# A change to a kernel

A Trainium2 kernel in raw Bass for eight cores. Each change is traced through the code before it is run; then its result is given, and at the end why.

## The inputs

From the reference program:

~~~python
kernel_name = 'mk_recurrent_d1_jaxref_1024_a8fac0'
~~~

The reference program's inputs, by name, type and shape, before any split over the cores:

~~~text
L0_attn_hidden_states: float32 [16, 2048, 1024]
L0_attn_x0_mu: float32 [1024]
L0_attn_x0_w: float32 [160, 1024]
L0_attn_x2_w: float32 [1024, 160]
L0_attn_x_bias: float32 [5, 1024]
L0_attn_r_w: float32 [512, 1024]
L0_attn_w_w1: float32 [64, 1024]
L0_attn_w_w2: float32 [512, 64]
L0_attn_w_b2: float32 [512]
L0_attn_k_w: float32 [512, 1024]
L0_attn_v_w: float32 [1024, 1024]
L0_attn_g_w: float32 [1024, 1024]
L0_attn_bonus: float32 [4, 128]
L0_attn_gn_w: float32 [1024]
L0_attn_gn_b: float32 [1024]
L0_attn_o_w: float32 [1024, 1024]
L0_ffn_w_gate: int32 [3072, 1024]
L0_ffn_w_up: int32 [3072, 1024]
L0_ffn_w_down: int32 [1024, 3072]
~~~

## The kernel

This version passes the check below. Parts that the changes do not touch are left out, as marked.

~~~python
import numpy as np
import concourse.bass as bass
import concourse.mybir as mybir
from concourse.bass_utils import run_bass_kernel_spmd
F32 = mybir.dt.float32
BF16 = mybir.dt.bfloat16
I32 = mybir.dt.int32
U8 = mybir.dt.uint8
AF = mybir.ActivationFunctionType
ALU = mybir.AluOpType
AX = mybir.AxisListType
B, L, D = 16, 2048, 1024
NCORES = 8
SPC = B // NCORES
T = 512
NMT = L // T
NST = T // 128
NC = D // 128
KD, VD, NH, DK, DV, CH = 512, 1024, 4, 128, 256, 32
GLR, LR, HHID = 64, 32, 3072
NHC = HHID // 128
EPS = 1e-5
INV127 = 1.0 / 127.0
NCH = T // CH
W33 = NCH * 33
def host_consts():
    t = np.arange(128)
    sel = np.tile((t[:, None] < t[None, :]).astype(np.uint8), (1, NH))
    sm = np.ones((128, NCH, 33), np.float32)
    sm[:, :, 0] = 0.0
    return {"c_ident": np.eye(128, dtype=np.float32), "c_sel": sel,
            "c_smask": sm.reshape(128, W33)}
IR, IW, IK, IV, IG = 0, 1, 2, 3, 4
X0_ORDER = [IW, IR, IK, IV, IG, IW, IW, IW]
def host_weights(inp):
    d = {}
    def lhsT_tiles(w):
        o, i = w.shape
        return np.ascontiguousarray(w.T.reshape(i // 128, 128, o).transpose(1, 0, 2))
    def halves(w):
        return np.stack([lhsT_tiles(w[0:512]), lhsT_tiles(w[512:1024])])
# ... lines 42 to 69 left out
    wd = np.asarray(inp["L0_ffn_w_down"])
    gu = np.stack([wg.reshape(NHC, 128, NC, 128).transpose(0, 3, 2, 1),
                   wu.reshape(NHC, 128, NC, 128).transpose(0, 3, 2, 1)], axis=2)
    d["w_gu"] = np.ascontiguousarray(gu)
    d["w_fd"] = np.ascontiguousarray(
        wd.T.reshape(NHC, 128, 2, 512).transpose(2, 1, 0, 3))
    return d
WSHAPES = {
# ... lines 78 to 83 left out
    "w_gnw": ([128, D], F32), "w_gnb": ([128, D], F32),
    "w_x0mu": ([128, NC], F32),
    "w_gu": ([NHC, 128, 2, NC, 128], I32), "w_fd": ([2, 128, NHC, 512], I32),
    "c_ident": ([128, 128], F32), "c_sel": ([128, NH * 128], U8),
    "c_smask": ([128, W33], F32),
}
N_MT = SPC * NMT
LAST = N_MT - 1
NGU = 4
RING = ["r", "k", "v0", "v1", "g0", "g1", "o0", "o1"]
LAST_CAST_GU = [3 if h < NGU else 2 + (h + h // 4) % 4 for h in range(NHC)]
LAST_CAST_RING = [3, 3, 3, 3, 4, 4, 1, 1]
LAST_CAST_WD = [[0, 0, 0, 0], [0, 0, 0, 0]]
LAST_CAST = 5
MIX_POS = {IW: 0, IR: 1, IK: 2, IV: 3, IG: 4}
XIN_SLOT = {IW: 0, IR: 1, IK: 0, IV: 1, IG: 0}
def tally(uses):
    casts = plain = kept = 0
    for i, last in uses:
        if i <= last:
            casts += 1
            kept += i == last
        else:
            plain += 1
    return casts, plain, kept
def gu_counts(it, hc):
    return tally([(i, LAST_CAST_GU[h]) for i in range(it + 1)
                  for h in range(hc % NGU, NHC, NGU) if (i, h) <= (it, hc)])
def ring_counts(it, j):
    return tally([(i, LAST_CAST_RING[h]) for i in range(it + 1)
                  for h in range(j % 4, 8, 4) if (i, h) <= (it, j)])
def wd_counts(it, half, g):
    return tally([(i, LAST_CAST_WD[h][g]) for i in range(it + 1)
                  for h in range(2) if (i, h) <= (it, half)])
def build_program():
    nc = bass.Bass("TRN2", target_bir_lowering=False)
    x_d = nc.dram_tensor("x", [SPC, L, D], F32, kind="ExternalInput").ap()
    out_d = nc.dram_tensor("out", [SPC, L, D], F32, kind="ExternalOutput").ap()
    wdr = {n: nc.dram_tensor(n, shp, dt, kind="ExternalInput").ap()
           for n, (shp, dt) in WSHAPES.items()}
    kept_gu = nc.dram_tensor("kept_gu", [NHC, 128, 2, NC, 128], BF16).ap()
    kept_ring = nc.dram_tensor("kept_ring", [8, 128, NC, 512], BF16).ap()
    kept_wd = nc.dram_tensor("kept_wd", [2, 4, 128, 6, 512], BF16).ap()
    ring_src = [wdr["w_r"], wdr["w_k"], wdr["w_v"][0], wdr["w_v"][1],
                wdr["w_g"][0], wdr["w_g"][1], wdr["w_o"][0], wdr["w_o"][1]]
    A = nc.alloc_sbuf_tensor
    sb_ring = A("sb_ring", [128, 4, NC, 512], BF16)
    sb_wx0 = A("sb_wx0", [128, NC, 256], BF16)
    sb_ww1 = A("sb_ww1", [128, NC, GLR], BF16)
# ... lines 133 to 141 left out
    sb_smask = A("sb_smask", [128, W33], BF16)
    sb_wd = A("sb_wd", [128, NHC, 512], BF16)
    sb_gu = A("sb_gu", [128, NGU, 2, NC, 128], BF16)
    sb_hall = A("sb_hall", [128, NHC, T], BF16)
    sb_xnT = A("sb_xnT", [128, NC, T], BF16)
    sb_dT = A("sb_dT", [128, NC, T], BF16)
# ... lines 148 to 204 left out
    PB = [nc.alloc_psum_tensor("PB%d" % i, [128, 512], F32) for i in range(8)]
    GB = [PB[0], PB[2]]
    UB = [PB[1], PB[3]]
    PM = PB[4:8]
# ... lines 209 to 214 left out
    sems = {}
    def S(name):
        if name not in sems:
            sems[name] = nc.alloc_semaphore(name)
        return sems[name]
    (d_id, d_cst, d_x0w, d_x2w, d_w2c, d_gn) = (
        S("d_" + n) for n in ("id", "cst", "x0w", "x2w", "w2c", "gn"))
    d_x = [S("d_x0"), S("d_x1")]
    d_res = [S("d_res%d" % t) for t in range(NST)]
    d_out = [S("d_out%d" % t) for t in range(NST)]
    d_gu = [S("d_gu%d" % i) for i in range(NGU)]
    d_ring = [S("d_ring%d" % i) for i in range(4)]
    d_wd = [S("d_wd%d" % i) for i in range(4)]
    l_gu = [S("l_gu%d" % i) for i in range(NGU)]
    l_ring = [S("l_ring%d" % i) for i in range(4)]
    l_wd = [S("l_wd%d" % i) for i in range(4)]
    k_gu = [S("k_gu%d" % i) for i in range(NGU)]
    k_ring = [S("k_ring%d" % i) for i in range(4)]
    k_wd = [S("k_wd%d" % i) for i in range(4)]
    (a_stat, a_x5, a_silu, a_h1, a_q, a_k, a_we, a_exE, a_exI, a_exS, a_dd,
     a_v, a_g, a_D, a_ksT, a_ogT) = (S("a_" + n) for n in (
         "stat", "x5", "silu", "h1", "q", "k", "we", "exE", "exI", "exS", "dd",
         "v", "g", "D", "ksT", "ogT"))
    (v_init, v_xnt, v_xnT, v_xin0, v_mx, v_xin, v_h, v_qk, v_dg, v_scan, v_suf,
     v_fac, v_S, v_o, v_sel, v_bn, v_og, v_sg, v_out) = (
         S("v_" + n) for n in (
             "init", "xnt", "xnT", "xin0", "mx", "xin", "h", "qk", "dg", "scan",
             "suf", "fac", "S", "o", "sel", "bn", "og", "sg", "out"))
    (t_xn, t_gu, t_x0, t_mx, t_w1, t_r, t_k, t_w2, t_dg, t_v, t_g, t_mt, t_ks,
     t_ow, t_wd, t_D, t_og, t_O) = (S("t_" + n) for n in (
         "xn", "gu", "x0", "mx", "w1", "r", "k", "w2", "dg", "v", "g", "mt",
         "ks", "ow", "wd", "D", "og", "O"))
# ... lines 247 to 254 left out
        def _(e):
            for s_ in all_sems[0::5]:
                e.sem_clear(s_)
        @pre.gpsimd
        def _(e):
            for s_ in all_sems[1::5]:
                e.sem_clear(s_)
        @pre.scalar
        def _(e):
            for s_ in all_sems[2::5]:
                e.sem_clear(s_)
        @pre.vector
        def _(e):
            for s_ in all_sems[3::5]:
                e.sem_clear(s_)
        @pre.tensor
        def _(e):
            for s_ in all_sems[4::5]:
                e.sem_clear(s_)
    def tok(it, t):
        s, m = divmod(it, NMT)
        return s, slice(m * T + t * 128, m * T + (t + 1) * 128)
    def out_banks(it, t):
        return PB[2:4] if it == LAST and t == 2 else P_o
    def d_unit(u):
        return (u % 4, u // 4)
    def sync_program(e):
        def load_x(it, j):
            n = 4 * it + j
            s, ts = tok(it, j)
            if it == 0:
                e.dma_start(x_first[j], x_d[s, ts, :]).then_inc(
                    d_x[j] if j < 2 else d_xp[j - 2], 16)
                return
            if j < 2:
                e.wait_ge(t_v, 8 * it)
            else:
                e.wait_ge(v_xnt, n - 1)
            e.dma_start(x_ln[j % 2], x_d[s, ts, :]).then_inc(d_x[j % 2], 16)
        def load_res(it, t):
            s, ts = tok(it, t)
            if t < 2:
                e.wait_ge(t_g, 8 * (it + 1))
            else:
                e.wait_ge(t_D, 8 * it + 5)
            e.dma_start(res[t], x_d[s, ts, :]).then_inc(d_res[t], 16)
        def store_out(it, t):
            s, ts = tok(it, t)
            e.wait_ge(v_out, 4 * it + t + 1)
            if it == LAST and t == 3:
                e.dma_start(out_d[s, ts, 0:512], res[t][:, 0:512]
                            ).then_inc(d_out[t], 16)
                e.wait_ge(v_out, 4 * it + t + 2)
                e.dma_start(out_d[s, ts, 512:1024], res[t][:, 512:1024]
                            ).then_inc(d_out[t], 16)
                return
            e.dma_start(out_d[s, ts, :], res[t]).then_inc(d_out[t], 16)
        def replicate_x5(it, n):
            if n == IG:
                e.wait_ge(t_mx, 10 * it + 2 * MIX_POS[IR] + 2)
            else:
                e.wait_ge(a_x5, it + 1)
            for j in range(4):
                e.dma_start(x5_rep[n][32 * j:32 * j + 32, :], x5_src[n]
                            ).then_inc(d_rep[n], 16)
        def keep_gu(it, hc):
            if it != LAST_CAST_GU[hc]:
                return
            e.wait_ge(d_gu[hc % NGU], 16 * gu_counts(it, hc)[0])
            e.dma_start(kept_gu[hc], sb_gu[:, hc % NGU]
                        ).then_inc(k_gu[hc % NGU], 16)
        def keep_ring(it, j):
            if it != LAST_CAST_RING[j]:
                return
            e.wait_ge(d_ring[j % 4], 32 * ring_counts(it, j)[0])
            e.dma_start(kept_ring[j], sb_ring[:, j % 4]
                        ).then_inc(k_ring[j % 4], 16)
        def keep_wd(it, half, g):
            if it != LAST_CAST_WD[half][g]:
                return
            e.wait_ge(d_wd[g], 32 * wd_counts(it, half, g)[0])
            e.dma_start(kept_wd[half, g], sb_wd[:, 6 * g:6 * g + 6, :]
                        ).then_inc(k_wd[g], 16)
        for j in range(NST):
            load_x(0, j)
        e.dma_start(sb_x0mu[:], wdr["w_x0mu"]).then_inc(d_cst, 16)
        e.dma_start(sb_xb[:], wdr["w_xb"]).then_inc(d_cst, 16)
        e.dma_start(sb_sel[:], wdr["c_sel"]).then_inc(d_cst, 16)
        for it in range(N_MT):
            nxt = it + 1 < N_MT
            keep_gu(it, 4)
            keep_gu(it, 5)
            replicate_x5(it, IR)
            replicate_x5(it, IK)
            replicate_x5(it, IV)
# ... lines 350 to 360 left out
            for hc in range(17, 22):
                keep_gu(it, hc)
            if nxt:
                load_x(it + 1, 0)
                load_x(it + 1, 1)
            keep_ring(it, 5)
            keep_gu(it, 22)
            keep_gu(it, 23)
            load_res(it, 0)
            load_res(it, 1)
            if nxt:
                load_x(it + 1, 2)
            for g in range(4):
                keep_wd(it, 0, g)
            if nxt:
                load_x(it + 1, 3)
            keep_ring(it, 6)
            keep_ring(it, 7)
            if nxt:
                for hc in range(4):
                    keep_gu(it + 1, hc)
            load_res(it, 2)
            load_res(it, 3)
            store_out(it, 0)
            for g in range(4):
                keep_wd(it, 1, g)
            store_out(it, 1)
            if nxt:
                keep_ring(it + 1, 0)
                keep_ring(it + 1, 1)
            store_out(it, 2)
            store_out(it, 3)
        for t in range(NST):
            e.wait_ge(d_out[t], 16 * (N_MT + t // 3))
    def pool_program(e):
        def cast_gu(it, hc):
            if it > LAST_CAST_GU[hc]:
                return
            n = it * NHC + hc
            sl = hc % NGU
            if n >= NGU:
                e.wait_ge(t_gu, n - NGU + 1)
                kept = gu_counts(*divmod(n - NGU, NHC))[2]
                if kept:
                    e.wait_ge(k_gu[sl], 16 * kept)
            e.dma_start(sb_gu[:, sl], wdr["w_gu"][hc],
                        max_dma_last_dim=8192).then_inc(d_gu[sl], 16)
        def cast_ring(it, j, p):
            if it > LAST_CAST_RING[j]:
                return
            sl = j % 4
            if p:
                e.dma_start(sb_ring[:, sl, 4:8], ring_src[j][:, 4:8],
                            max_dma_last_dim=8192).then_inc(d_ring[sl], 16)
                return
            if j < 2 and it:
                e.wait_ge(t_g, 8 * it - 4 + 4 * j)
            elif j < 4 and it:
                e.wait_ge(t_O, 4 * it)
            elif j == 4:
                e.wait_ge(t_r, it + 1)
            elif j == 5:
                e.wait_ge(t_k, it + 1)
            elif j >= 6:
                e.wait_ge(t_v, 8 * it + 4 * (j - 5))
            kept = ring_counts(it, j)[2] - (it == LAST_CAST_RING[j])
            if kept:
                e.wait_ge(k_ring[sl], 16 * kept)
            e.dma_start(sb_ring[:, sl, 0:4], ring_src[j][:, 0:4],
                        max_dma_last_dim=8192).then_inc(d_ring[sl], 16)
        def cast_wd(it, half, g, p):
            if it > LAST_CAST_WD[half][g]:
                return
            c0 = 6 * g + 3 * p
            if p:
                e.dma_start(sb_wd[:, c0:c0 + 3, :],
                            wdr["w_fd"][half, :, c0:c0 + 3, :],
                            max_dma_last_dim=8192).then_inc(d_wd[g], 16)
                return
            k = 2 * it + half
            if k:
                if g < 3:
                    e.wait_ge(t_wd, 3 * (k - 1) + g + 1)
                else:
                    e.wait_ge(t_D, 4 * k)
            kept = wd_counts(it, half, g)[2] - (it == LAST_CAST_WD[half][g])
            if kept:
                e.wait_ge(k_wd[g], 16 * kept)
            e.dma_start(sb_wd[:, c0:c0 + 3, :],
                        wdr["w_fd"][half, :, c0:c0 + 3, :],
                        max_dma_last_dim=8192).then_inc(d_wd[g], 16)
        def ln_rstd(it, j):
            n = 4 * it + j
            st = sb_ls[:, j, :]
            lr = sb_lr[:, j, :]
            if it == 0 and j % 2 == 0:
                e.wait_ge(v_lbn, j // 2 + 1)
                e.tensor_scalar(out=lr[:, 3:4], in0=lr[:, 1:2], scalar1=EPS,
                                scalar2=None, op0=ALU.add).then_inc(p_var, 1)
                e.wait_ge(p_var, n + 1)
                e.tensor_tensor(out=lr[:, 4:5], in0=lr[:, 3:4],
                                in1=sb_mh[:, 0:1], op=ALU.pow).then_inc(p_ln, 1)
                return
            stats = n - 1 if it else j // 2 + 1
            e.wait_ge(a_stat, stats)
            if it:
                e.wait_ge(v_xnt, n - 3)
            e.tensor_scalar(out=lr[:, 0:1], in0=st[:, 0:1], scalar1=1.0 / D,
                            scalar2=None, op0=ALU.mult)
            e.tensor_scalar(out=lr[:, 1:2], in0=st[:, 1:2], scalar1=1.0 / D,
                            scalar2=EPS, op0=ALU.mult, op1=ALU.add
                            ).then_inc(p_mean, 1)
            e.wait_ge(p_mean, stats)
            e.tensor_tensor(out=lr[:, 2:3], in0=lr[:, 0:1], in1=lr[:, 0:1],
                            op=ALU.mult).then_inc(p_msq, 1)
            e.wait_ge(p_msq, stats)
            e.tensor_tensor(out=lr[:, 3:4], in0=lr[:, 1:2], in1=lr[:, 2:3],
                            op=ALU.subtract).then_inc(p_var, 1)
            e.wait_ge(p_var, n + 1)
            e.tensor_tensor(out=lr[:, 4:5], in0=lr[:, 3:4], in1=sb_mh[:, 0:1],
                            op=ALU.pow).then_inc(p_ln, 1)
        def gn_rstd(it, t):
            n = 4 * it + t
            e.wait_ge(v_bn, n + 1)
            if n:
                e.wait_ge(v_og, n)
            e.tensor_scalar(out=sb_ve[:], in0=sb_mv[:, :, 1], scalar1=EPS,
                            scalar2=None, op0=ALU.add).then_inc(p_ve, 1)
            e.wait_ge(p_ve, n + 1)
            e.tensor_tensor(out=sb_rs[:], in0=sb_ve[:], in1=sb_mh[:],
                            op=ALU.pow).then_inc(p_gn, 1)
        e.memset(sb_mh[:], -0.5).then_inc(p_init, 1)
        e.dma_start(sb_id[:], wdr["c_ident"]).then_inc(d_id, 16)
        ln_rstd(0, 0)
        cast_gu(0, 0)
        cast_gu(0, 1)
        ln_rstd(0, 1)
        e.dma_start(sb_wx0[:], wdr["w_x0"]).then_inc(d_x0w, 16)
        ln_rstd(0, 2)
        e.dma_start(sb_wx2[:], wdr["w_x2"]).then_inc(d_x2w, 16)
        cast_gu(0, 2)
        ln_rstd(0, 3)
        e.dma_start(sb_ww1[:], wdr["w_w1"]).then_inc(d_x2w, 16)
        cast_gu(0, 3)
        cast_ring(0, 0, 0)
        cast_ring(0, 0, 1)
        cast_gu(0, 4)
        cast_gu(0, 5)
        e.dma_start(sb_ww2[:], wdr["w_w2"]).then_inc(d_w2c, 16)
        e.dma_start(sb_u[:], wdr["w_u"]).then_inc(d_w2c, 16)
        e.dma_start(sb_smask[:], wdr["c_smask"]).then_inc(d_w2c, 16)
        cast_gu(0, 6)
        cast_gu(0, 7)
# ... lines 514 to 523 left out
        cast_gu(0, 14)
        cast_ring(0, 3, 0)
        cast_gu(0, 15)
        cast_ring(0, 3, 1)
        cast_gu(0, 16)
        cast_ring(0, 4, 0)
        cast_gu(0, 17)
        cast_gu(0, 18)
        cast_ring(0, 4, 1)
        e.dma_start(sb_gnw[:], wdr["w_gnw"]).then_inc(d_gn, 16)
        e.dma_start(sb_gnb[:], wdr["w_gnb"]).then_inc(d_gn, 16)
        cast_gu(0, 19)
        cast_wd(0, 0, 0, 0)
        cast_gu(0, 20)
        cast_ring(0, 5, 0)
        cast_gu(0, 21)
        cast_gu(0, 22)
        cast_ring(0, 5, 1)
        cast_gu(0, 23)
        cast_wd(0, 0, 0, 1)
        for g in range(1, 4):
            cast_wd(0, 0, g, 0)
            cast_wd(0, 0, g, 1)
        for it in range(N_MT):
            nxt = it + 1 < N_MT
            if it:
                for hc in range(4, 8):
                    cast_gu(it, hc)
                for j in range(2, 6):
                    for p in range(2):
                        cast_ring(it, j, p)
                        cast_gu(it, 4 * j + 2 * p)
                        cast_gu(it, 4 * j + 2 * p + 1)
            else:
                for j in (6, 7):
                    cast_ring(0, j, 0)
                    cast_ring(0, j, 1)
            if it == 1:
                for j in (6, 7):
                    cast_ring(1, j, 0)
                    cast_ring(1, j, 1)
            if nxt:
                ln_rstd(it + 1, 0)
                if it:
                    for hc in range(4):
                        cast_gu(it + 1, hc)
            for t in range(NST):
                if nxt and t < 3:
                    ln_rstd(it + 1, t + 1)
                gn_rstd(it, t)
                if t == 1:
                    for g in range(4):
                        cast_wd(it, 1, g, 0)
                        cast_wd(it, 1, g, 1)
                if t == 2 and it == 0:
                    for hc in range(4):
                        cast_gu(1, hc)
                if t == 2 and nxt:
                    for j in (0, 1):
                        cast_ring(it + 1, j, 0)
                        cast_ring(it + 1, j, 1)
    def scalar_program(e):
        def load_gu(it, hc):
            if it >= N_MT or it <= LAST_CAST_GU[hc]:
                return
            sl = hc % NGU
            kept = gu_counts(it, hc)[2]
            if it <= LAST_CAST + 1:
                e.wait_ge(k_gu[sl], 16 * kept)
            e.dma_start(sb_gu[:, sl], kept_gu[hc]).then_inc(l_gu[sl], 16)
        def load_ring(it, j):
            if it >= N_MT or it <= LAST_CAST_RING[j]:
                return
            sl = j % 4
            kept = ring_counts(it, j)[2]
            if it <= LAST_CAST + 1:
                e.wait_ge(k_ring[sl], 16 * kept)
            e.dma_start(sb_ring[:, sl], kept_ring[j]).then_inc(l_ring[sl], 16)
        def load_wd(it, half, g):
            if it >= N_MT or it <= LAST_CAST_WD[half][g]:
                return
            k = 2 * it + half
            if g < 3:
                e.wait_ge(t_wd, 3 * (k - 1) + g + 1)
            if it <= LAST_CAST + 1:
                e.wait_ge(k_wd[g], 16 * wd_counts(it, half, g)[2])
            e.dma_start(sb_wd[:, 6 * g:6 * g + 6, :], kept_wd[half, g]
                        ).then_inc(l_wd[g], 16)
        def ln_stat(it, j):
            n = 4 * it + j
            if it:
                src = x_ln[j % 2]
                e.wait_ge(d_x[j % 2], 16 * (n // 2))
                e.wait_ge(p_ln, n - 3)
                e.wait_ge(v_h, NHC * it)
            else:
                src = x_first[j]
                e.wait_ge(d_x[1] if j == 1 else d_xp[1], 16)
            e.drain()
            e.activation(out=junk, in_=src, func=AF.Copy,
                         bias=0.0, scale=1.0, accum_out=sb_ls[:, j, 0:1])
            e.drain()
            e.activation(out=junk, in_=src, func=AF.Square,
                         accum_out=sb_ls[:, j, 1:2]).then_inc(a_stat, 1)
        def silu_gu(it, hc):
            p = hc % 2
            n = it * NHC + hc
            e.wait_ge(t_gu, n + 1)
            if n >= 2:
                e.wait_ge(v_h, n - 1)
            e.activation(out=sb_scr[:, p, :], in_=GB[p][:], func=AF.Silu,
                         bias=0.0, scale=INV127).then_inc(a_silu, 1)
            load_gu(*divmod(n + NGU, NHC))
        def silu_down(it, u):
            t, half = d_unit(u)
            e.wait_ge(t_D, 8 * it + u + 1)
            if u == 0 and it:
                e.wait_ge(v_sg, 4 * it)
            e.activation(out=gff[:, t * D + half * 512:t * D + half * 512 + 512],
                         in_=PB[u % 2][:], func=AF.Silu, bias=0.0, scale=INV127
                         ).then_inc(a_D, 1)
        def copy_ksT(it, t):
            e.wait_ge(t_ks, 4 * it + t + 1)
            e.activation(out=sb_ksT[:].rearrange("p h t -> p (h t)"),
                         in_=P_tr[:, 0:512], func=AF.Copy, bias=0.0, scale=1.0
                         ).then_inc(a_ksT, 1)
        def copy_ogT(it, t):
            n = 4 * it + t
            e.wait_ge(t_og, n + 1)
            if n:
                e.wait_ge(t_O, n)
            e.activation(out=sb_ogT[:].rearrange("p c t -> p (c t)"), in_=P_og,
                         func=AF.Copy, bias=0.0, scale=1.0).then_inc(a_ogT, 1)
# ... lines 657 to 697 left out
        silu_gu(0, 1)
        for it in range(N_MT):
            nxt = it + 1 < N_MT
            e.wait_ge(t_x0, it + 1)
            e.activation(out=sb_x5[:, 0, :], in_=PM[2][:], func=AF.Tanh)
# ... lines 703 to 736 left out
            for half in range(2):
                for t in range(NST):
                    e.wait_ge(t_v, 8 * it + 4 * half + t + 1)
                    if half == 0 and t == 0 and it:
                        e.wait_ge(v_o, 4 * it)
                    e.activation(out=sb_v[:, t, half * 512:half * 512 + 512],
# ... lines 743 to 748 left out
            for hc in range(19, 24):
                silu_gu(it, hc)
                if hc in (20, 22):
                    load_ring(it, hc // 2 - 4)
            if nxt:
                ln_stat(it + 1, 0)
            for half in range(2):
                if half == 1:
                    copy_ksT(it, 0)
                for t in range(NST):
                    e.wait_ge(t_g, 8 * it + 4 * half + t + 1)
                    e.activation(out=sb_gate[:, t, half * 512:half * 512 + 512],
                                 in_=PM[t][:], func=AF.Silu).then_inc(a_g, 1)
                load_ring(it + 1, half)
            for t in range(NST):
                if nxt and t < 3:
                    ln_stat(it + 1, t + 1)
                if t >= 2:
# ... lines 767 to 784 left out
    def vector_program(e):
        def make_h(it, hc):
            p = hc % 2
            n = it * NHC + hc
            e.wait_ge(a_silu, n + 1)
            if hc == 0 and it:
                e.wait_ge(t_D, 8 * it)
            e.scalar_tensor_tensor(out=sb_hall[:, hc, :], in0=UB[p][:],
                                   scalar=INV127, in1=sb_scr[:, p, :],
                                   op0=ALU.mult, op1=ALU.mult).then_inc(v_h, 1)
        def ln_xnt(it, j):
            n = 4 * it + j
            e.wait_ge(p_ln, n + 1)
            if n >= 2:
                e.wait_ge(t_xn, n - 1)
            e.tensor_scalar(out=xnt[j % 2],
                            in0=x_ln[j % 2] if it else x_first[j],
                            scalar1=sb_lr[:, j, 0:1], op0=ALU.subtract,
                            scalar2=sb_lr[:, j, 4:5], op1=ALU.mult
                            ).then_inc(v_xnt, 1)
        def copy_xnT(it, j):
            n = 4 * it + j
            e.wait_ge(t_xn, n + 1)
            if j == 0 and it:
                e.wait_ge(t_gu, NHC * it)
            e.tensor_copy(out=sb_xnT[:, :, j * 128:(j + 1) * 128],
                          in_=P_tr.rearrange("p (c t) -> p c t", c=NC)
                          ).then_inc(v_xnT, 1)
# ... lines 813 to 835 left out
        def mix_half(it, n, half):
# ... lines 837 to 839 left out
            if half == 0:
                if n == IW:
                    if it:
                        e.wait_ge(t_g, 8 * it)
                        e.wait_ge(d_out[0], 16 * it)
                        e.wait_ge(d_out[1], 16 * it)
# ... lines 846 to 859 left out
        def mix_sum(it, n):
            p = XIN_SLOT[n]
            e.drain()
            e.tensor_tensor(out=sb_xin[:, p], in0=sb_xin[:, p], in1=sb_xnT[:],
                            op=ALU.add).then_inc(v_xin, 1)
        def bcast(g):
            return g.unsqueeze(2).broadcast_to([128, NH * NCH, CH])
        def chunks(x):
            return x[:].rearrange("p h (c j) -> p (h c) j", j=CH)
        def flat(x):
            return x[:].rearrange("p h t -> p (h t)")
        def qk_product(it):
            e.wait_ge(a_q, 4 * it + 4)
            e.wait_ge(a_k, 4 * it + 4)
            if it:
                e.wait_ge(t_mt, 4 * it)
            e.tensor_tensor(out=flat(sb_x64), in0=flat(sb_q), in1=flat(sb_k),
                            op=ALU.mult).then_inc(v_qk, 1)
        def clear_pads(it):
            e.memset(sb_wc[:, :, :, 0:1], 0.0)
        def copy_diag(it):
            e.wait_ge(t_dg, it + 1)
            e.tensor_copy(out=sb_diag[:], in_=PM[3][:, 0:16]).then_inc(v_dg, 1)
# ... lines 883 to 928 left out
            def half_blocks(x, half):
                return x[:].rearrange("p h (b f j) -> p (h b) f j", f=2, j=64
                                      )[:, :, half, :].rearrange(
                                          "p b (c j) -> p b c j", j=CH)
# ... lines 933 to 945 left out
        def select_scores(it, t):
            e.wait_ge(t_mt, 4 * it + t + 1)
            if it == 0 and t == 0:
                e.wait_ge(d_cst, 48)
            e.copy_predicated(out=sb_mt[:].rearrange("p h t -> p (h t)"),
                              mask=sb_sel[:], data=P_mt[:]).then_inc(v_sel, 1)
        def update_state(it, t):
            e.wait_ge(t_ow, 4 * it + t + 1)
            for h in range(NH):
                e.scalar_tensor_tensor(
                    out=sb_S[:, h, :], in0=sb_S[:, h, :],
                    scalar=sb_GS[:, 4 * h + t:4 * h + t + 1],
                    in1=P_w[h // 2][:, 256 * (h % 2):256 * (h % 2) + 256],
                    op0=ALU.mult, op1=ALU.add)
            e.drain()
            e.tensor_copy(out=sb_Sb[:].rearrange("p h v -> p (h v)"),
                          in_=sb_S[:].rearrange("p h v -> p (h v)")
                          ).then_inc(v_S, 1)
        def evac_o(it, t):
            for h in range(NH):
                i = e.scalar_tensor_tensor(
                    out=o_sb[:, 256 * h:256 * h + 256],
                    in0=sb_v[:, t, 256 * h:256 * h + 256],
                    scalar=sb_diag[:, 4 * t + h:4 * t + h + 1],
                    in1=P_o[h // 2][:, 256 * (h % 2):256 * (h % 2) + 256],
                    op0=ALU.mult, op1=ALU.add)
            i.then_inc(v_o, 1)
# ... lines 973 to 1038 left out
        def first_stat(j):
            e.wait_ge(d_x[j] if j < 2 else d_xp[j - 2], 16)
            e.bn_stats(out=sb_bs[:, 2 * (j % 2), :], in_=x_first[j][:, 0:512])
            e.bn_stats(out=sb_bs[:, 2 * (j % 2) + 1, :],
                       in_=x_first[j][:, 512:1024])
            e.drain()
            e.bn_aggr(out=sb_lr[:, j, 0:2],
                      in_=sb_bs[:, 2 * (j % 2):2 * (j % 2) + 2, :].rearrange(
                          "p a b -> p (a b)")).then_inc(v_lbn, 1)
# ... lines 1048 to 1054 left out
        make_h(0, 1)
        for it in range(N_MT):
            nxt = it + 1 < N_MT
            mix_half(it, IW, 0)
            make_h(it, 2)
# ... lines 1060 to 1096 left out
            make_h(it, 23)
            if nxt:
                ln_xnt(it + 1, 0)
            select_scores(it, 0)
            for t in range(NST):
                update_state(it, t)
                evac_o(it, t)
                if nxt:
                    copy_xnT(it + 1, t)
                if t < 3:
                    select_scores(it, t + 1)
                group_norm(it, t)
                if nxt and t < 3:
                    ln_xnt(it + 1, t + 1)
                if t >= 2:
                    output(it, t - 2)
            if nxt:
                shift_and_xin0(it + 1)
                make_h(it + 1, 0)
            output(it, 2)
            if nxt:
                make_h(it + 1, 1)
            output(it, 3)
    def tensor_program(e):
        def xn_transpose(it, j):
# ... lines 1122 to 1125 left out
            if it:
                e.wait_ge(a_ksT, 4 * (it - 1) + j + 1)
            elif j >= 2:
                e.wait_ge(v_xnT, n - 1)
            dst = P_tr if it else P_first[j % 2]
            for c in range(NC):
                i = e.transpose(dst[:, c * 128:(c + 1) * 128],
                                xnt[j % 2][:, c * 128:(c + 1) * 128], sb_id[:])
            i.then_inc(t_xn, 1)
        def gate_up(it, hc):
            p = hc % 2
            n = it * NHC + hc
            sl = n % NGU
            casts, plain, _ = gu_counts(it, hc)
            if it <= LAST_CAST_GU[hc]:
                e.wait_ge(d_gu[sl], 16 * casts)
            else:
                e.wait_ge(l_gu[sl], 16 * plain)
            if hc < 2:
                e.wait_ge(v_xnT, 4 * (it + 1))
                if it:
                    e.wait_ge(a_D, 8 * it - 1)
                    e.wait_ge(v_sel, 4 * it)
            else:
                e.wait_ge(v_h, n - 1)
            for c in range(NC):
                e.matmul(GB[p][:], sb_gu[:, sl, 0, c, :], sb_xnT[:, c, :],
                         start=(c == 0), stop=(c == NC - 1))
            if hc == 0 and it:
                e.wait_ge(a_D, 8 * it)
            for c in range(NC):
                i = e.matmul(UB[p][:], sb_gu[:, sl, 1, c, :], sb_xnT[:, c, :],
                             start=(c == 0), stop=(c == NC - 1))
            i.then_inc(t_gu, 1)
        def wait_ring(it, j):
            casts, plain, _ = ring_counts(it, j)
            if it <= LAST_CAST_RING[j]:
                e.wait_ge(d_ring[j % 4], 32 * casts)
            else:
                e.wait_ge(l_ring[j % 4], 16 * plain)
        def wait_wd(it, half, g):
            casts, plain, _ = wd_counts(it, half, g)
            if it <= LAST_CAST_WD[half][g]:
                e.wait_ge(d_wd[g], 32 * casts)
            else:
                e.wait_ge(l_wd[g], 16 * plain)
        def mix_round(it, n, half):
            if half:
                e.wait_ge(v_mx, 40 * it + 8 * MIX_POS[n] + 4)
            elif n != IW:
                e.wait_ge(d_rep[n], 64 * (it + 1))
            for j in range(4):
                if n == IW:
                    x5 = sb_x5[32 * j:32 * j + 32, min(j, 1), :]
                else:
                    x5 = x5_rep[n][32 * j:32 * j + 32, :]
                i = e.matmul(PM[j][:], sb_wx2[32 * j:32 * j + 32, n, half, :],
                             x5, start=True, stop=True,
                             tile_position=(32 * j, 0))
            i.then_inc(t_mx, 1)
        def wait_xin(it, n):
            e.wait_ge(v_xin, 5 * it + MIX_POS[n] + 1)
        def scores(it, t):
            if t == 0:
                e.wait_ge(v_fac, it + 1)
                e.wait_ge(v_h, NHC * (it + 1))
            else:
                e.wait_ge(v_sel, 4 * it + t)
            b = 128 * t
            for h in range(NH):
                o0 = 128 * h
                for c in range(4):
                    q0 = b + 32 * c
                    e.matmul(P_mt[32 * c:32 * c + 32, o0 + 32 * c:o0 + 32 * c + 32],
                             sb_ke[:, h, q0:q0 + 32], sb_q[:, h, q0:q0 + 32],
                             start=True, stop=True, tile_position=(0, 32 * c),
                             skip_group_check=True)
                for c in (0, 2):
                    q0 = b + 32 * c
                    e.matmul(P_mt[32 * c:32 * c + 32,
                                  o0 + 32 * c + 32:o0 + 32 * c + 64],
                             sb_k[:, h, q0:q0 + 32], sb_q[:, h, q0 + 32:q0 + 64],
                             start=True, stop=True, tile_position=(0, 32 * c),
                             skip_group_check=True)
                i = e.matmul(P_mt[0:64, o0 + 64:o0 + 128],
                             sb_x64[:, h, b:b + 64], sb_x64[:, h, b + 64:b + 128],
                             start=True, stop=True, tile_position=(0, 0),
                             skip_group_check=True)
            i.then_inc(t_mt, 1)
        def ks_transpose(it, t):
            if t == 0:
                e.wait_ge(v_h, NHC * (it + 1))
            elif it + 1 < N_MT:
                e.wait_ge(v_xnT, 4 * (it + 1) + t)
            else:
                e.wait_ge(a_ksT, 4 * it + t)
            for h in range(NH):
                i = e.transpose(P_tr[:, h * 128:(h + 1) * 128],
                                sb_ks[:, h, 128 * t:128 * t + 128], sb_id[:])
            i.then_inc(t_ks, 1)
        def out_and_kv(it, t):
# ... lines 1227 to 1233 left out
            for h in range(NH):
                po = P_o[h // 2][:, 256 * (h % 2):256 * (h % 2) + 256]
                vv = sb_v[:, t, h * 256:(h + 1) * 256]
                if t == 0:
                    e.wait_ge(a_g, 8 * it + 5 + h // 2)
                e.matmul(po, sb_mt[:, h, :], vv, start=True, stop=False,
                         skip_group_check=True)
                e.matmul(po, sb_qt[:, h, 128 * t:128 * t + 128], sb_Sb[:, h, :],
                         start=False, stop=True, skip_group_check=True)
            for h in range(NH):
                pw = P_w[h // 2][:, 256 * (h % 2):256 * (h % 2) + 256]
                if t == 0:
                    e.wait_ge(a_g, 8 * it + 7 + h // 2)
                i = e.matmul(pw, sb_ksT[:, h, :],
                             sb_v[:, t, h * 256:(h + 1) * 256],
                             start=True, stop=True, skip_group_check=True)
            i.then_inc(t_ow, 1)
        def down_first(it, u):
            t, half = d_unit(u)
            if u >= 2:
                e.wait_ge(a_D, 8 * it + u - 1)
            for hc in range(12):
                if hc % 6 == 0 and t == 0:
                    wait_wd(it, half, hc // 6)
                i = e.matmul(PB[u % 2][:], sb_hall[:, hc, 128 * t:128 * t + 128],
                             sb_wd[:, hc, :], start=(hc == 0), stop=False,
                             skip_group_check=True)
                if t == 3 and hc % 6 == 5:
                    i.then_inc(t_wd, 1)
        def down_second(it, u):
            t, half = d_unit(u)
            for hc in range(12, NHC):
                if hc % 6 == 0 and t == 0:
                    wait_wd(it, half, hc // 6)
                i = e.matmul(PB[u % 2][:], sb_hall[:, hc, 128 * t:128 * t + 128],
                             sb_wd[:, hc, :], start=False, stop=(hc == NHC - 1),
                             skip_group_check=True)
                if t == 3 and hc == 17:
                    i.then_inc(t_wd, 1)
            i.then_inc(t_D, 1)
        def og_transpose(it, t):
            s = min(t + 2, 3)
            e.wait_ge(v_og, 4 * it + t + 1)
            e.wait_ge(v_S, 4 * it + s + 1)
            if t == 3 or (it == LAST and t == 2):
                e.wait_ge(a_ogT, 4 * it + t)
            for c in range(NC):
                i = e.transpose(P_og[:, c * 128:(c + 1) * 128],
                                sb_gate[:, t, c * 128:(c + 1) * 128], sb_id[:])
            i.then_inc(t_og, 1)
        def out_proj(it, t):
            po = out_banks(it, t)
            e.wait_ge(a_ogT, 4 * it + t + 1)
            e.wait_ge(v_o, 4 * it + min(t + 2, 3) + 1)
            if it == LAST and t == 2:
                e.wait_ge(a_ksT, 4 * it + 4)
                e.wait_ge(v_sel, 4 * it + 4)
            elif it == LAST and t == 3:
                e.wait_ge(v_sg, 4 * it + 2)
            elif t >= 2:
                e.wait_ge(v_sg, 4 * it + t)
            for half in range(2):
                wait_ring(it, 6 + half)
                for c in range(NC):
                    i = e.matmul(po[half][:], sb_ogT[:, c, :],
                                 sb_ring[:, 2 + half, c, :], start=(c == 0),
                                 stop=(c == NC - 1), skip_group_check=True)
                if it == LAST and t == 3 and half == 0:
                    i.then_inc(t_O, 1)
            i.then_inc(t_O, 1)
# ... lines 1304 to 1307 left out
        for it in range(N_MT):
            nxt = it + 1 < N_MT
            e.wait_ge(v_xin0, it + 1)
            if it == 0:
                e.wait_ge(d_x0w, 16)
            else:
                e.wait_ge(a_ogT, 4 * it)
            for c in range(NC):
# ... lines 1316 to 1324 left out
            if it == 0:
                e.wait_ge(d_x2w, 32)
            else:
                e.wait_ge(v_sg, 4 * it)
            mix_round(it, IW, 0)
# ... lines 1330 to 1347 left out
            for kt in range(4):
                for c in range(NC):
                    i = e.matmul(PM[kt][:],
                                 sb_ring[:, 0, c, kt * 128:(kt + 1) * 128],
                                 sb_xin[:, 1, c, :], start=(c == 0),
                                 stop=(c == NC - 1))
# ... lines 1354 to 1363 left out
            for kt in range(4):
                for c in range(NC):
                    i = e.matmul(PM[kt][:],
                                 sb_ring[:, 1, c, kt * 128:(kt + 1) * 128],
                                 sb_xin[:, 0, c, :], start=(c == 0),
                                 stop=(c == NC - 1))
# ... lines 1370 to 1396 left out
            for half in range(2):
                wait_ring(it, 2 + half)
                for t in range(NST):
                    if half == 0:
                        e.wait_ge(a_we, 4 * it + t + 1)
                    else:
                        e.wait_ge(a_v, 8 * it + t + 1)
                    for c in range(NC):
                        i = e.matmul(PM[t][:],
                                     sb_xin[:, 1, c, 128 * t:128 * t + 128],
                                     sb_ring[:, 2 + half, c, :], start=(c == 0),
                                     stop=(c == NC - 1))
                    i.then_inc(t_v, 1)
# ... lines 1410 to 1418 left out
            for half in range(2):
# ... lines 1420 to 1423 left out
                for t in range(NST):
                    if half == 1:
                        e.wait_ge(a_g, 8 * it + t + 1)
                    for c in range(NC):
                        i = e.matmul(PM[t][:],
                                     sb_xin[:, 0, c, 128 * t:128 * t + 128],
                                     sb_ring[:, half, c, :], start=(c == 0),
                                     stop=(c == NC - 1))
                    i.then_inc(t_g, 1)
            for t in range(NST):
                out_and_kv(it, t)
                if nxt:
                    xn_transpose(it + 1, t)
                if t < 3:
                    scores(it, t + 1)
                if it == 0 and t == 2:
                    og_transpose(0, 0)
                    ks_transpose(0, 3)
                    out_proj(0, 0)
                    down_first(0, 4)
                    down_second(0, 4)
                    down_first(0, 5)
                    down_second(0, 5)
                    continue
                down_first(it, 2 * t)
                if t >= 2:
                    og_transpose(it, t - 2)
                down_second(it, 2 * t)
                if t < 3:
                    ks_transpose(it, t + 1)
                if t >= 2:
                    out_proj(it, t - 2)
                if t == 3 and not nxt:
                    og_transpose(it, 2)
                down_first(it, 2 * t + 1)
                if t == 3 and not nxt:
                    out_proj(it, 2)
                    og_transpose(it, 3)
                down_second(it, 2 * t + 1)
            if nxt:
                og_transpose(it, 2)
                gate_up(it + 1, 0)
# ... lines 1466 to 1476 left out
def kernel(**inputs):
# ... lines 1478 to 1482 left out
    for nm, (shp, dt) in WSHAPES.items():
        src = wts[nm] if nm in wts else cons[nm]
        base[nm] = np.ascontiguousarray(src)
    in_maps = []
# ... lines 1487 to 1494 left out
~~~

## The check

Each version is built for the chip and then run in the instruction-level simulator with its race detector on. The run must end, and the outputs must be finite and agree with the reference within bounds. A version can fail by a data race, a semaphore race, a deadlock, NaN or inf, wrong values, a read of memory that it has not written, or a refusal by the build. The simulator fills memory that was never written with NaN and refuses most reads of bytes that still belong to an earlier tile.

## Change 1, to the kernel above

~~~diff
--- before.py
+++ after.py
@@ -93,7 +93,6 @@
 RING = ["r", "k", "v0", "v1", "g0", "g1", "o0", "o1"]
 LAST_CAST_GU = [3 if h < NGU else 2 + (h + h // 4) % 4 for h in range(NHC)]
 LAST_CAST_RING = [3, 3, 3, 3, 4, 4, 1, 1]
-LAST_CAST_WD = [[0, 0, 0, 0], [0, 0, 0, 0]]
 LAST_CAST = 5
 MIX_POS = {IW: 0, IR: 1, IK: 2, IV: 3, IG: 4}
 XIN_SLOT = {IW: 0, IR: 1, IK: 0, IV: 1, IG: 0}
@@ -112,9 +111,6 @@
 def ring_counts(it, j):
     return tally([(i, LAST_CAST_RING[h]) for i in range(it + 1)
                   for h in range(j % 4, 8, 4) if (i, h) <= (it, j)])
-def wd_counts(it, half, g):
-    return tally([(i, LAST_CAST_WD[h][g]) for i in range(it + 1)
-                  for h in range(2) if (i, h) <= (it, half)])
 def build_program():
     nc = bass.Bass("TRN2", target_bir_lowering=False)
     x_d = nc.dram_tensor("x", [SPC, L, D], F32, kind="ExternalInput").ap()
@@ -224,7 +220,7 @@
     d_out = [S("d_out%d" % t) for t in range(NST)]
     d_gu = [S("d_gu%d" % i) for i in range(NGU)]
     d_ring = [S("d_ring%d" % i) for i in range(4)]
-    d_wd = [S("d_wd%d" % i) for i in range(4)]
+    d_wd = [[S("d_wd%d%d" % (h, i)) for i in range(4)] for h in range(2)]
     l_gu = [S("l_gu%d" % i) for i in range(NGU)]
     l_ring = [S("l_ring%d" % i) for i in range(4)]
     l_wd = [S("l_wd%d" % i) for i in range(4)]
@@ -278,6 +274,12 @@
         return PB[2:4] if it == LAST and t == 2 else P_o
     def d_unit(u):
         return (u % 4, u // 4)
+    def wd_place(it, half, g):
+        if it or not half:
+            return sb_wd[:, 6 * g:6 * g + 6, :]
+        if g < 2:
+            return sb_ring[:, g, 0:6, :]
+        return sb_wd[:, 6 * g - 12:6 * g - 6, :]
     def sync_program(e):
         def load_x(it, j):
             n = 4 * it + j
@@ -330,10 +332,10 @@
             e.dma_start(kept_ring[j], sb_ring[:, j % 4]
                         ).then_inc(k_ring[j % 4], 16)
         def keep_wd(it, half, g):
-            if it != LAST_CAST_WD[half][g]:
+            if it:
                 return
-            e.wait_ge(d_wd[g], 32 * wd_counts(it, half, g)[0])
-            e.dma_start(kept_wd[half, g], sb_wd[:, 6 * g:6 * g + 6, :]
+            e.wait_ge(d_wd[half][g], 32)
+            e.dma_start(kept_wd[half, g], wd_place(it, half, g)
                         ).then_inc(k_wd[g], 16)
         for j in range(NST):
             load_x(0, j)
@@ -374,6 +376,8 @@
                 keep_wd(it, 0, g)
             if nxt:
                 load_x(it + 1, 3)
+            keep_wd(it, 1, 0)
+            keep_wd(it, 1, 1)
             keep_ring(it, 6)
             keep_ring(it, 7)
             if nxt:
@@ -382,8 +386,8 @@
             load_res(it, 2)
             load_res(it, 3)
             store_out(it, 0)
-            for g in range(4):
-                keep_wd(it, 1, g)
+            keep_wd(it, 1, 2)
+            keep_wd(it, 1, 3)
             store_out(it, 1)
             if nxt:
                 keep_ring(it + 1, 0)
@@ -413,7 +417,10 @@
                 e.dma_start(sb_ring[:, sl, 4:8], ring_src[j][:, 4:8],
                             max_dma_last_dim=8192).then_inc(d_ring[sl], 16)
                 return
-            if j < 2 and it:
+            if j < 2 and it == 1:
+                e.wait_ge(t_wd, 4 + j)
+                e.wait_ge(k_wd[j], 32)
+            elif j < 2 and it:
                 e.wait_ge(t_g, 8 * it - 4 + 4 * j)
             elif j < 4 and it:
                 e.wait_ge(t_O, 4 * it)
@@ -428,27 +435,17 @@
                 e.wait_ge(k_ring[sl], 16 * kept)
             e.dma_start(sb_ring[:, sl, 0:4], ring_src[j][:, 0:4],
                         max_dma_last_dim=8192).then_inc(d_ring[sl], 16)
-        def cast_wd(it, half, g, p):
-            if it > LAST_CAST_WD[half][g]:
-                return
-            c0 = 6 * g + 3 * p
-            if p:
-                e.dma_start(sb_wd[:, c0:c0 + 3, :],
-                            wdr["w_fd"][half, :, c0:c0 + 3, :],
-                            max_dma_last_dim=8192).then_inc(d_wd[g], 16)
-                return
-            k = 2 * it + half
-            if k:
-                if g < 3:
-                    e.wait_ge(t_wd, 3 * (k - 1) + g + 1)
+        def cast_wd(half, g, p):
+            dst = wd_place(0, half, g)
+            if half and not p:
+                if g < 2:
+                    e.wait_ge(t_g, 4 + 4 * g)
                 else:
-                    e.wait_ge(t_D, 4 * k)
-            kept = wd_counts(it, half, g)[2] - (it == LAST_CAST_WD[half][g])
-            if kept:
-                e.wait_ge(k_wd[g], 16 * kept)
-            e.dma_start(sb_wd[:, c0:c0 + 3, :],
-                        wdr["w_fd"][half, :, c0:c0 + 3, :],
-                        max_dma_last_dim=8192).then_inc(d_wd[g], 16)
+                    e.wait_ge(t_wd, g - 1)
+                    e.wait_ge(k_wd[g - 2], 16)
+            e.dma_start(dst[:, 3 * p:3 * p + 3, :],
+                        wdr["w_fd"][half, :, 6 * g + 3 * p:6 * g + 3 * p + 3, :],
+                        max_dma_last_dim=8192).then_inc(d_wd[half][g], 16)
         def ln_rstd(it, j):
             n = 4 * it + j
             st = sb_ls[:, j, :]
@@ -533,17 +530,17 @@
         e.dma_start(sb_gnw[:], wdr["w_gnw"]).then_inc(d_gn, 16)
         e.dma_start(sb_gnb[:], wdr["w_gnb"]).then_inc(d_gn, 16)
         cast_gu(0, 19)
-        cast_wd(0, 0, 0, 0)
+        cast_wd(0, 0, 0)
         cast_gu(0, 20)
         cast_ring(0, 5, 0)
         cast_gu(0, 21)
         cast_gu(0, 22)
         cast_ring(0, 5, 1)
         cast_gu(0, 23)
-        cast_wd(0, 0, 0, 1)
+        cast_wd(0, 0, 1)
         for g in range(1, 4):
-            cast_wd(0, 0, g, 0)
-            cast_wd(0, 0, g, 1)
+            cast_wd(0, g, 0)
+            cast_wd(0, g, 1)
         for it in range(N_MT):
             nxt = it + 1 < N_MT
             if it:
@@ -567,18 +564,22 @@
                 if it:
                     for hc in range(4):
                         cast_gu(it + 1, hc)
+                else:
+                    for g in range(2):
+                        cast_wd(1, g, 0)
+                        cast_wd(1, g, 1)
             for t in range(NST):
                 if nxt and t < 3:
                     ln_rstd(it + 1, t + 1)
                 gn_rstd(it, t)
-                if t == 1:
-                    for g in range(4):
-                        cast_wd(it, 1, g, 0)
-                        cast_wd(it, 1, g, 1)
+                if t == 1 and it == 0:
+                    for g in range(2, 4):
+                        cast_wd(1, g, 0)
+                        cast_wd(1, g, 1)
                 if t == 2 and it == 0:
                     for hc in range(4):
                         cast_gu(1, hc)
-                if t == 2 and nxt:
+                if t == (2 if it else 3) and nxt:
                     for j in (0, 1):
                         cast_ring(it + 1, j, 0)
                         cast_ring(it + 1, j, 1)
@@ -600,13 +601,16 @@
                 e.wait_ge(k_ring[sl], 16 * kept)
             e.dma_start(sb_ring[:, sl], kept_ring[j]).then_inc(l_ring[sl], 16)
         def load_wd(it, half, g):
-            if it >= N_MT or it <= LAST_CAST_WD[half][g]:
+            if it == 0:
                 return
             k = 2 * it + half
-            if g < 3:
+            if k == 2 and g < 2:
+                e.wait_ge(t_D, 8)
+                e.wait_ge(k_wd[g + 2], 32)
+            elif g < 3:
                 e.wait_ge(t_wd, 3 * (k - 1) + g + 1)
             if it <= LAST_CAST + 1:
-                e.wait_ge(k_wd[g], 16 * wd_counts(it, half, g)[2])
+                e.wait_ge(k_wd[g], 32)
             e.dma_start(sb_wd[:, 6 * g:6 * g + 6, :], kept_wd[half, g]
                         ).then_inc(l_wd[g], 16)
         def ln_stat(it, j):
@@ -1164,11 +1168,10 @@
             else:
                 e.wait_ge(l_ring[j % 4], 16 * plain)
         def wait_wd(it, half, g):
-            casts, plain, _ = wd_counts(it, half, g)
-            if it <= LAST_CAST_WD[half][g]:
-                e.wait_ge(d_wd[g], 32 * casts)
+            if it == 0:
+                e.wait_ge(d_wd[half][g], 32)
             else:
-                e.wait_ge(l_wd[g], 16 * plain)
+                e.wait_ge(l_wd[g], 16 * (2 * it - 1 + half))
         def mix_round(it, n, half):
             if half:
                 e.wait_ge(v_mx, 40 * it + 8 * MIX_POS[n] + 4)
@@ -1248,6 +1251,8 @@
                              sb_v[:, t, h * 256:(h + 1) * 256],
                              start=True, stop=True, skip_group_check=True)
             i.then_inc(t_ow, 1)
+        def wd_col(it, half, hc):
+            return wd_place(it, half, hc // 6)[:, hc % 6, :]
         def down_first(it, u):
             t, half = d_unit(u)
             if u >= 2:
@@ -1256,7 +1261,7 @@
                 if hc % 6 == 0 and t == 0:
                     wait_wd(it, half, hc // 6)
                 i = e.matmul(PB[u % 2][:], sb_hall[:, hc, 128 * t:128 * t + 128],
-                             sb_wd[:, hc, :], start=(hc == 0), stop=False,
+                             wd_col(it, half, hc), start=(hc == 0), stop=False,
                              skip_group_check=True)
                 if t == 3 and hc % 6 == 5:
                     i.then_inc(t_wd, 1)
@@ -1266,7 +1271,8 @@
                 if hc % 6 == 0 and t == 0:
                     wait_wd(it, half, hc // 6)
                 i = e.matmul(PB[u % 2][:], sb_hall[:, hc, 128 * t:128 * t + 128],
-                             sb_wd[:, hc, :], start=False, stop=(hc == NHC - 1),
+                             wd_col(it, half, hc), start=False,
+                             stop=(hc == NHC - 1),
                              skip_group_check=True)
                 if t == 3 and hc == 17:
                     i.then_inc(t_wd, 1)
@@ -1437,10 +1443,10 @@
                 if t < 3:
                     scores(it, t + 1)
                 if it == 0 and t == 2:
+                    down_first(0, 4)
                     og_transpose(0, 0)
                     ks_transpose(0, 3)
                     out_proj(0, 0)
-                    down_first(0, 4)
                     down_second(0, 4)
                     down_first(0, 5)
                     down_second(0, 5)
~~~

### Trace

1. The diff in order:
 - `LAST_CAST_WD` and `wd_counts` go.
 - `d_wd` becomes one semaphore per half and group, eight instead of four. `k_wd` and `l_wd` stay one per group.
 - `wd_place` is new. For it 0, half 1, g 0 and 1 live in `sb_ring` slots 0 and 1 (columns 0:6), and g 2 and 3 in `sb_wd` columns 0:6 and 6:12.
 - `keep_wd` waits `d_wd[half][g]` 32. On sync, (1,0) and (1,1) move before `keep_ring(it, 6)`.
 - `cast_ring` for it 1, j<2 waits `t_wd` 4+j and `k_wd[j]` 32.
 - `cast_wd(half, g, p)` gets new waits and new call places in pool. `cast_ring(1, 0..1)` moves to t 3.
 - `load_wd` for k 2, g<2 waits `t_D` 8 and `k_wd[g+2]` 32. Its `it >= N_MT` guard goes.
 - `wait_wd` counts and `wd_col` change. `down_first(0,4)` moves before `og_transpose(0,0)`.

2. Shapes. `sb_ring[:, g, 0:6, :]` is [128, 6, 512] BF16, and so is `sb_wd[:, 6g-12:6g-6, :]`. `dst[:, 3p:3p+3, :]` matches `w_fd[half, :, 6g+3p:6g+3p+3, :]`. `wd_col` gives [128, 512], a legal moving operand in SBUF. The int32 to bf16 cast stays on the gpsimd queue, where the Trainium skill page on DMA requires casts. No new SBUF is allocated.

3. Are ring slots 0 and 1 free when `cast_wd(1, 0..1)` writes them? Slot 0 holds j 4 and slot 1 holds j 5 in it 0, each read by four `t_g` matmul groups. The last increments are 4 and 8, and `e.wait_ge(t_g, 4 + 4 * g)` waits exactly those. `keep_ring(0, 4)` does not fire, since `LAST_CAST_RING[4]` is 4. `out_proj` reads slots 2 and 3. The slots are free.

4. Are they released before `cast_ring(1, 0)`? Half 1 is units 4 to 7. At u 7, hc 5 gives `t_wd` 4 and hc 11 gives 5, the last reads of slots 0 and 1. `k_wd[j]` 32 is the sum of `keep_wd(0,0,j)` and `keep_wd(0,1,j)`, so a full total covers both reads by DMA. Part p 1 follows on the same issuing queue. This hand-over is covered.

5. Could pool block there? Before it, `gn_rstd(0,3)` is already issued. PE reaches `down_first(0,7)` through `out_proj(0,1)`, which needs no later pool work. Sync reaches `keep_wd(0,1,1)` after `load_x(1,3)`, which waits `v_xnt` 6, hence `p_ln` 6 from `ln_rstd(1,1)` at t 0. No cycle appears.

6. PE order at it 0, t 2: `down_first(0,4)` needs `a_D` 3 and `d_wd[1][0..1]`. Pool issued those casts before t 0. `down_second(0,4)` needs groups 2 and 3, cast at pool t 1 after `t_wd` 1 and 2 from u 3, which PE issued at its t 1. In later iterations `down_first(it,4)` already precedes `og_transpose(it,0)`. Scalar's unit order is partly left out, so nothing rests on it.

7. `sb_wd` groups 0 and 1 are overwritten by `cast_wd(1, 2..3)`. PE's half 0 reads end at `t_wd` 1 and 2, which `e.wait_ge(t_wd, g - 1)` covers. The other reader is `keep_wd(0,0,g-2)`, a DMA out of the same columns, and its cover is `e.wait_ge(k_wd[g - 2], 16)`.

8. Can anything but `keep_wd(0,0,0)` feed `k_wd[0]` before that wait passes? `keep_wd(0,1,0)` increments the same `k_wd[0]`. Sync issues it after `load_x(1,3)` and `d_wd[1][0]` 32. That cast waits only `t_g` 4 and is issued before pool's t 0. `load_x(1,3)` needs `ln_rstd(1,1)`, also before the t 1 wait. Neither path waits on `k_wd[0]` 16.

9. So both keeps can be in flight together on `k_wd[0]`, while pool waits for 16 out of an eventual 32. Does sharing the sync queue order them? The Trainium skill page on DMA says no: completion is not FIFO per issuing engine, each transfer posts its increments engine by engine, and two DMAs in flight on one semaphore can fill each other's count. Sixteen can be made of some increments from each keep, with `keep_wd(0,0,0)` still reading `sb_wd[:, 0:6, :]`. `k_wd[1]` has the same pattern for g 3.

10. Did the earlier code have this? There `cast_wd(0, 1, g, 0)` waited `k_wd[g]` 16 before it started, and `keep_wd(0, 1, g)` waited `d_wd[g]` 64, which that cast fed. The second keep was therefore behind the first one's completion. The new half 1 casts for g 0 and 1 drop the chain. `d_wd` was split per half, which covers the equivalent overlap of casts, but `k_wd` was not split.

11. For g 2 and 3, `k_wd[2]` and `k_wd[3]` are waited only at 32, a full total, so their keeps may overlap without ambiguity.

12. `load_wd(1,0,g)` for g<2: `t_D` 8 ends all half 1 reads of `sb_wd` columns 0:12, and `k_wd[g+2]` 32 ends the keeps of the bytes there. `k_wd[g]` 32 shows the DRAM copy written. For g 2, `t_wd` 6 is later than its last read at 3. `wait_wd` asks for `l_wd` 16 at (1,0), 32 at (1,1) and 240 at (7,1), one per load. `t_wd` 4 and `t_D` 8 both come from u 7 with no PE wait between them at it 0, so the stronger wait adds no PE cycle. The callers are left out, so the lost `N_MT` guard cannot be judged.

13. Weighing: the waits `k_wd[0]` 16 and `k_wd[1]` 16 can be met by increments of two unordered DMAs. No printed line puts the second keep behind the wait. The consequence in memory would be an overwrite of bytes that the first keep still reads, but the ambiguous wait comes first. The forecast is a semaphore race, with some doubt over whether the check treats one queue's DMAs as ordered.

Verdict before the run: it fails with a semaphore race (chance of passing: 23 in 100).

### Result

The version failed with a semaphore race.

~~~text
SemaphoreRace: Pool (I-789) waits for semaphore $152 k_wd0 >= 16, which can be met by SP (I-234) (incremented it to 16) and also by SP (I-244) (incremented it to 32): on hardware the wait may pass after either.
~~~

## Trying a fix

Step 9 names it: Pool I-789 is `e.wait_ge(k_wd[g - 2], 16)` for `k_wd0`; SP I-234 is likely `keep_wd(0, 0, 0)` and SP I-244 `keep_wd(0, 1, 0)`. `k_wd[1]` has the same slip. Each keep needs its own semaphore, as `d_wd` already has per half.

~~~diff
--- before.py
+++ after.py
@@ -227,5 +227,5 @@
     k_gu = [S("k_gu%d" % i) for i in range(NGU)]
     k_ring = [S("k_ring%d" % i) for i in range(4)]
-    k_wd = [S("k_wd%d" % i) for i in range(4)]
+    k_wd = [[S("k_wd%d%d" % (h, i)) for i in range(4)] for h in range(2)]
     (a_stat, a_x5, a_silu, a_h1, a_q, a_k, a_we, a_exE, a_exI, a_exS, a_dd,
      a_v, a_g, a_D, a_ksT, a_ogT) = (S("a_" + n) for n in (
@@ -337,5 +337,5 @@
             e.wait_ge(d_wd[half][g], 32)
             e.dma_start(kept_wd[half, g], wd_place(it, half, g)
-                        ).then_inc(k_wd[g], 16)
+                        ).then_inc(k_wd[half][g], 16)
         for j in range(NST):
             load_x(0, j)
@@ -420,5 +420,5 @@
             if j < 2 and it == 1:
                 e.wait_ge(t_wd, 4 + j)
-                e.wait_ge(k_wd[j], 32)
+                e.wait_ge(k_wd[1][j], 16)
             elif j < 2 and it:
                 e.wait_ge(t_g, 8 * it - 4 + 4 * j)
@@ -443,5 +443,5 @@
                 else:
                     e.wait_ge(t_wd, g - 1)
-                    e.wait_ge(k_wd[g - 2], 16)
+                    e.wait_ge(k_wd[0][g - 2], 16)
             e.dma_start(dst[:, 3 * p:3 * p + 3, :],
                         wdr["w_fd"][half, :, 6 * g + 3 * p:6 * g + 3 * p + 3, :],
@@ -607,9 +607,9 @@
             if k == 2 and g < 2:
                 e.wait_ge(t_D, 8)
-                e.wait_ge(k_wd[g + 2], 32)
+                e.wait_ge(k_wd[1][g + 2], 16)
             elif g < 3:
                 e.wait_ge(t_wd, 3 * (k - 1) + g + 1)
             if it <= LAST_CAST + 1:
-                e.wait_ge(k_wd[g], 32)
+                e.wait_ge(k_wd[half][g], 16)
             e.dma_start(sb_wd[:, 6 * g:6 * g + 6, :], kept_wd[half, g]
                         ).then_inc(l_wd[g], 16)
~~~

Each `k_wd[half][g]` now gets one keep of 16, so no wait has two sources. The ring hand-over waits for the half 1 keep; `load_wd(1, 0, g)` waits for its own DRAM copy and, for g below 2, also for the half 1 keep that reads its columns. Four more semaphores should fit. What remains is the left-out callers of `load_wd` and a fault the first one may hide. Chance of passing: 85 in 100.

The patched version passed the check.

The pass confirms the cause and the patch, which was not run on a chip. It cures the fault: each element of `k_wd` now has one keep and a full total of 16. Both keeps may still overlap, so the change is kept whole, at the price of four semaphores. The hunks were tested together, so the run does not prove each alone; nor does it show the left-out callers of `load_wd`.

## Why change 1 failed

The deciding rule comes from the Trainium skill page on DMA: the engines that carry a transfer post their increments separately, so two DMAs in flight on one semaphore can fill a partial total together. Before the change, the second cast waited for the first keep's 16 and fed the second keep, which chained them. A chip could overwrite bytes still being copied to `kept_wd[0, 0]` and reload bad weights later (not run).

The trace in hindsight. Step 9 decided it, on the ground laid in step 8, and step 10 correctly found the lost chain.

One number is false. Step 12 says "240 at (7,1)"; `16 * (2 * it - 1 + half)` gives 16 * 14 = 224, one 16 for each of the 14 loads from k 2 to k 15. The verdict does not depend on it.

The result settles the doubt in step 13 over whether the checker treats DMAs of one queue as ordered: it does not for this pair. The message does not mention `k_wd[1]`, which has the same pattern; the patched version separates that one too. Step 12 left the lost `N_MT` guard open because the callers are left out, and the patched version passes with it still removed.

To carry over. When a change drops the wait that held a second DMA behind the first, check every wait for a partial total on a completion semaphore the two still share. The second's increments are safe if they are ordered after that wait, or after the increments that it counts.
